# A change to a kernel

A Trainium2 kernel in raw Bass. Each change is traced through the code before it is run; then its result is given, and at the end why.

## The inputs

From the reference program:

~~~python
kernel_name = 'mk_adj_preln_d1_adj_128_a03a24'
_drawn_inputs = setup_inputs
def setup_inputs(seed: int = 0):
    np.random.seed(seed)
    _w = jnp.asarray
    def _rec_inputs():
        import jax
        import jax.numpy as jnp
        _gk = jax.random.key(seed)
        x = -0.000929 + 1 * jax.random.normal(jax.random.fold_in(_gk, 1), (8192, 128), jnp.float32)
        _a = jax.random.bernoulli(jax.random.fold_in(_gk, 2), 0.000976562, (8192, 8192))
        _a = jnp.logical_or(_a, jnp.eye(8192, dtype=bool))
        _af = _a.astype(jnp.float32)
        _af = _af * jax.random.uniform(jax.random.fold_in(_gk, 3), (8192, 8192), jnp.float32, 0.05, 1e+09)
        adj = _af
        return x, adj
    x, adj = _rec_inputs()
    def _L0_gnn_setup():
        import jax, jax.numpy as jnp
        import numpy as np
        N, F_IN, F_OUT, H = (8192, 128, 128, 4)
        NEG = -1000000000.0
        key = jax.random.key(seed)
        k1, k2, k3, k4, k5 = jax.random.split(key, 5)
        x = jax.random.normal(k1, (N, F_IN), dtype=jnp.float32)
        edge = jax.random.uniform(k2, (N, N)) < 0.05
        mask = jnp.where(edge, 0.0, NEG).astype(jnp.float32)
        def xavier(k, shape, fan_in, fan_out):
            lim = float(np.sqrt(6.0 / (fan_in + fan_out)))
            return jax.random.uniform(k, shape, minval=-lim, maxval=lim, dtype=jnp.float32)
        W = xavier(k3, (H, F_IN, F_OUT), F_IN, F_OUT)
        a_src = xavier(k4, (H, F_OUT), F_OUT, 1)
        a_tgt = xavier(k5, (H, F_OUT), F_OUT, 1)
        return {'x': x, 'mask': mask, 'W': W, 'a_src': a_src, 'a_tgt': a_tgt}
    _L0_gnn_all = _L0_gnn_setup()
    _L0_gnn_in = {k: v for k, v in _L0_gnn_all.items() if k in ('W', 'a_src', 'a_tgt', )}
    del _L0_gnn_all
    return {
        "x": x,
        "adj": adj,
        "L0_gnn_W": _L0_gnn_in["W"],
        "L0_gnn_a_src": _L0_gnn_in["a_src"],
        "L0_gnn_a_tgt": _L0_gnn_in["a_tgt"],
    }
def setup_inputs(seed=0):
    import zlib
    import numpy as np
    out = dict(_drawn_inputs(seed))
    spreads = {}
    factors = {}
    for name, (base, spread) in spreads.items():
        noise = np.random.default_rng([zlib.crc32(name.encode()), seed]).standard_normal(out[name].shape)
        drawn = base * np.exp(spread * noise) if base else spread * noise
        out[name] = jnp.asarray(drawn.astype(out[name].dtype))
    for name, factor in factors.items():
        out[name] = (out[name] * factor).astype(out[name].dtype)
    return out
~~~

## The kernel

This version passes the check below. Parts that the changes do not touch are left out, as marked.

~~~python
from contextlib import ExitStack
import concourse.bass as bass
from concourse import mybir
P = 128
F32 = mybir.dt.float32
I32 = mybir.dt.int32
U32 = mybir.dt.uint32
ALU = mybir.AluOpType
ACT = mybir.ActivationFunctionType
AX = mybir.AxisListType
EPS = 1e-5
SLOPE = 0.2
KAPPA = 2.0 ** -5
GAP = 16.5 / KAPPA
UNDERFLOW = 105.0
ROUNDING = 2.0 ** -22
class Arena:
    def __init__(self, tensor, start=0):
        self.tensor, self.at = tensor, start
    def take(self, dims, dt=F32):
        words = 1
        for d in dims:
# ... lines 23 to 33 left out
def gat_kernel(nc, x, adj, W, a_src, a_tgt, out):
    N, F = x.shape
    H, _, O = W.shape
    NT = N // P
    CH = 8
    NC = NT // CH
    assert F == P and O == P and H * O == 512 and NT % (2 * CH) == 0
    with ExitStack() as ctx:
        def sb(name, shape, dt=F32):
            return ctx.enter_context(nc.sbuf_tensor(name, shape, dt))
        c = dict(N=N, F=F, H=H, O=O, NT=NT, CH=CH, NC=NC)
        c["w_sb"] = sb("w_sb", [P, H, O])
        c["wst"] = sb("wst", [P, 2 * H])
        c["ident"] = sb("ident", [P, P])
        c["ones"] = sb("ones", [P, P])
        c["mean"] = sb("mean", [P, NT])
        c["rstd"] = sb("rstd", [P, NT])
        c["nmr"] = sb("nmr", [P, NT])
        c["flag"] = sb("flag", [1, 1], I32)
        c["arena"] = sb("arena", [P, 52200])
# ... lines 54 to 57 left out
        c["psum"] = [ctx.enter_context(nc.psum_tensor(f"ps{b}", [P, 1024], F32)) for b in range(4)]
        peaked_path(nc, ctx, c, W, a_src, a_tgt)
        dense_path(nc, ctx, c)
def peaked_path(nc, ctx, c, W, a_src, a_tgt):
    N, F, H, O, NT = (c[k] for k in ("N", "F", "H", "O", "NT"))
    w_sb, wst, ident, ones, mean, rstd, nmr, flag = (
        c[k] for k in ("w_sb", "wst", "ident", "ones", "mean", "rstd", "nmr", "flag"))
    x_t, out_t, adj_r = (c[k] for k in ("x_t", "out_t", "adj_r"))
    NP = 4
    PT = NT // NP
    G = 8
    RT = NT // G
    RC = RT * P
    NQ = 3
    WIDE = NQ * P
    FULL = NT // NQ
    STRIPS = FULL + 1
    BODY = 3
    RING = 12
    AHEAD = RING - G
    LEAD = 3
    CHUNKS = NQ * G
    assert FULL * NQ + 1 == NT and FULL % BODY == 0 and BODY * G % RING == 0
    F1 = F + 1
    def sem(name):
        return ctx.enter_context(nc.semaphore(name))
    sums = nc.dram_tensor("sums", [N + P, F], F32).ap()
    sums_t = sums.rearrange("(t p) f -> p t f", p=P)
    sums_rows = sums.rearrange("(p t) f -> p (t f)", p=P)
    ZERO = (N + P) // P * F // 13
    A = Arena(c["arena"])
# ... lines 89 to 95 left out
    first = A.take([1])
    cert = A.take([BODY, NQ, G + 1])
    hist = A.take([NT, G + 1])
# ... lines 99 to 101 left out
    base = A.take([NQ])
# ... lines 103 to 108 left out
    zero = rows.rearrange("p i q f -> p (i q f)")[:, 0:ZERO]
# ... lines 110 to 112 left out
    wsq = A.take([2 * H])
    flag_f = A.take([1])
    half = A.take([NT])
    var = A.take([NT])
    B = Arena(c["arena"], S0 + (RING - 1) * RT * WIDE)
    a_bc = B.take([2, H, O])
    a_w = B.take([2, H, O])
    stats = B.take([NT, 6])
    assert B.at <= S0 + RING * RT * WIDE
    D = Arena(c["arena"], S0)
    BT = 4
# ... lines 124 to 138 left out
    s_w = sem("weights_landed")
    s_x = [sem(f"x{i}_landed") for i in range(NP)]
    s_ones = sem("ones_set")
    s_ident = sem("ident_set")
    s_zero = sem("zero_set")
    s_const = sem("constants_set")
    s_cleared = sem("sums_cleared")
    s_weight = sem("weights_of_columns")
    s_first = sem("least_weight_of_later")
    s_set = sem("setup_vector")
    s_sqrt = sem("setup_sqrt")
    s_stat = sem("layernorm_statistics")
    f_in = [sem(f"slot{n}_landed") for n in range(RING)]
    f_turn = sem("chunk_turned")
    f_exp = sem("chunk_exped")
    f_kept = sem("cert_kept")
    f_h = sem("h_tile")
# ... lines 156 to 159 left out
    f_nb = sem("bias_ready")
    f_up = sem("place_in_range")
# ... lines 162 to 171 left out
    f_added = sem("summands_added")
# ... lines 173 to 186 left out
    g_d = sem("check_vector")
    g_n = sem("check_norms")
    g_b = sem("check_turned")
    def number(g, i):
        return g * BODY + i
    def former_of(g, i):
        return (g, i - 1) if i else (g - 1, BODY - 1)
    def latter_of(g, i):
        return (g, i + 1) if i + 1 < BODY else (g + 1, 0)
    def known(g):
        return isinstance(g, int)
    def first_strip(g, i):
        return known(g) and number(g, i) == 0
    def last_strip(g, i):
        return known(g) and number(g, i) == FULL
    def subs(g, i):
        return 1 if last_strip(g, i) else NQ
    def strips_of(engine, body):
        for i in range(BODY):
            body(0, i)
        with engine.Fori(1, FULL // BODY - 1) as g:
            for i in range(BODY):
                body(g, i)
        for i in range(BODY):
            body(FULL // BODY - 1, i)
        body(FULL // BODY, 0)
    def slot(i, r):
        return (i * G + r) % RING
    def landed(g, i, r):
        return g * (16 * BODY * G // RING) + 16 * ((i * G + r) // RING + 1)
    def piece(i, r, nq):
        return ring[:, slot(i, r), 0:RT * nq * P].rearrange("p (t j) -> p t j", t=RT)
    def acc_of(nq):
        return acc[:, 0:RT * nq * P].rearrange("p (t j) -> p t j", t=RT)
    def order(nq):
        if nq == 1:
            return [(r, 0) for r in range(G)]
        return [(r, q) for q in range(nq) for r in range(LEAD)] + [(r, q) for r in range(LEAD, G) for q in range(nq)]
    def at(Q, n):
        return Q * CHUNKS + n
    def turned_before(Q, r):
        old = r - AHEAD if r >= AHEAD else r - AHEAD + G
        last = max(n for n, (rr, _) in enumerate(order(NQ)) if rr == old)
        return at(Q - (1 if r >= AHEAD else 2), last + 1)
    def added_before(engine, g, i):
        if not known(g) or number(g, i) > 1:
            engine.wait_ge(f_added, (number(g, i) - 1) * (NQ * 16))
    def tail_of(engine, body):
        with engine.Fori(0, G // 2 - 1) as kk:
            body(kk, True)
        body(G // 2 - 1, False)
    IDX_AT, SUM_AT, COPY_AT = 11, 16, 18
    NB = 2 * RT // BT
    STORED = 16 * (RT // BT)
    CHECKS = 20
    with nc.Block() as block:
        @block.sync
        def _(sp):
            sp.dma_start(w_sb[:, :, :], W.rearrange("h f o -> f h o")).then_inc(s_w, 16)
            sp.dma_start(a_bc[:, 0], a_src.partition_broadcast(P)).then_inc(s_w, 16)
            sp.dma_start(a_bc[:, 1], a_tgt.partition_broadcast(P)).then_inc(s_w, 16)
            for i in range(NP):
                sp.dma_start(h[:, i * PT:(i + 1) * PT, 0:F], x_t[:, i * PT:(i + 1) * PT, :]).then_inc(s_x[i], 16)
            sp.wait_ge(s_zero, 1)
            sp.dma_start(sums_rows, zero.unsqueeze(1).to_broadcast([P, 13, ZERO])).then_inc(s_cleared, 16)
            def strip(g, i):
                nq, Q = subs(g, i), number(g, i)
                for r in range(G):
                    if not (known(g) and Q * G + r < RING):
                        sp.wait_ge(f_turn, turned_before(Q, r))
                    elif slot(i, r) == RING - 1:
                        sp.wait_ge(s_set, 3)
                        sp.wait_ge(s_stat, 1)
                    cols = bass.ds(Q * WIDE, nq * P)
                    sp.dma_start(piece(i, r, nq), adj_r[r, :, :, cols]).then_inc(f_in[slot(i, r)], 16)
            strips_of(sp, strip)
            sp.wait_ge(f_turn, NT * G)
            for q in range(2):
                sp.dma_start(x_rows[:, q], x_t[:, q * RT:(q + 1) * RT, :]).then_inc(t_x[q], 16)
            sp.wait_ge(f_added, NT * 16)
            for k in range(G):
                sp.dma_start(agg[:, k * RT:(k + 1) * RT, :], sums_t[:, k * RT:(k + 1) * RT, :]).then_inc(t_agg[k], 16)
            def tail(kk, more):
                for q in range(2):
                    for b in range(RT // BT):
                        sp.wait_ge(t_o, (kk * 2 + q) * (RT // BT) + b + 1)
                        sp.dma_start(out_t[:, bass.ds((kk * 2 + q) * RT + b * BT, BT), :],
                                     osb[:, q, b * BT:(b + 1) * BT]).then_inc(t_out[q], 16)
                    if more:
                        sp.dma_start(x_rows[:, q], x_t[:, bass.ds((kk * 2 + q + 2) * RT, RT), :]).then_inc(t_x[q], 16)
            tail_of(sp, tail)
            for q in range(2):
                sp.wait_ge(t_out[q], STORED * (G // 2 + 1))
        @block.gpsimd
        def _(pool):
            pool.memset(zero, 0.0).then_inc(s_zero, 1)
            pool.memset(ones[:, :], 1.0).then_inc(s_ones, 1)
            pool.wait_ge(s_ones, 1)
            pool.affine_select(ident[:, :], ones[:, :], pattern=[[-1, P]], compare_op=ALU.is_equal,
                               fill=0.0, base=0, channel_multiplier=1).then_inc(s_ident, 1)
            pool.iota(place, [[1, RT], [RT, P]], 0, 0, allow_small_or_imprecise_dtypes=True)
            pool.iota(range_at, [[RC, G]], 0, 0, allow_small_or_imprecise_dtypes=True)
            pool.iota(first, [[0, 1]], -P // 2, 1, allow_small_or_imprecise_dtypes=True)
            pool.iota(dummy, [[0, 1]], N, 1, allow_small_or_imprecise_dtypes=True).then_inc(s_const, 1)
            pool.sem_inc(f_kept, BODY)
            pool.sem_inc(t_s1, 2)
            pool.sem_inc(t_out[0], STORED)
            pool.sem_inc(t_out[1], STORED)
            def former(g, i):
                nq, Q = subs(g, i), number(g, i)
                pool.wait_ge(f_exp, at(Q, nq * G) + 2)
                pool.tensor_copy(hist[:, bass.ds(Q * NQ, nq), :], cert[:, i, 0:nq, :]).then_inc(f_kept, 1)
                pool.wait_ge(f_rows, Q + 1)
                pool.wait_ge(f_target, Q + 1)
                for q in range(nq):
                    if not (first_strip(g, i) and q == 0):
                        pool.wait_ge(f_added, (Q * NQ + q) * 16)
                    pool.sem_inc(w_pool, 1)
                    pool.indirect_dma_start(sums, bass.IndirectOffsetOnAxis(target[:, i, q:q + 1], 0), rows[:, i, q, 0:F],
                                            None, compute_op=ALU.add).then_inc(f_added, 16)
            def strip(g, i):
                if not first_strip(g, i):
                    former(*former_of(g, i))
            pool.wait_ge(s_cleared, 16)
            strips_of(pool, strip)
            former(FULL // BODY, 0)
            def tail(kk, more):
                for b in range(NB):
                    n = kk * NB + b
                    pool.wait_ge(t_m, (n + 1) * (BT // 2) + 2)
                    pool.wait_ge(t_s1, n + 1)
                    pool.tensor_tensor(s2[:, b % 2], v[:, b, :, 0:2, :], v[:, b, :, 2:4, :], ALU.add).then_inc(t_s2, 1)
                    pool.wait_ge(t_s2, n + NB + 1)
                    pool.tensor_tensor(s1[:, b], s2[:, b % 2, :, 0, :], s2[:, b % 2, :, 1, :], ALU.add).then_inc(t_s1, 1)
            tail_of(pool, tail)
        @block.tensor
        def _(pe):
            def turn_maxima(g, i, q):
                nq, s = subs(g, i), number(g, i) * NQ + q
                pe.wait_ge(f_max, s + 1)
                if not (first_strip(g, i) and q == 0):
                    pe.wait_ge(f_up, s)
                for u in range(RT):
                    mm = pe.transpose(cells_ps[:, u * P:(u + 1) * P], acc_of(nq)[:, u, q * P:(q + 1) * P], ident[:, :])
                mm.then_inc(f_mt, 1)
            def turn_idx(g, i):
                pe.wait_ge(f_idx, number(g, i) + 1)
                for q in range(subs(g, i)):
                    mm = pe.transpose(idx_ps[:, q, :], idx[:, i, q:q + 1].to_broadcast([P, P]), ident[:, :])
                mm.then_inc(f_idt, 1)
            def sum_same(g, i):
                Q = number(g, i)
                pe.wait_ge(f_same, Q + 1)
                if not first_strip(g, i):
                    pe.wait_ge(f_rows, Q)
                for q in range(subs(g, i)):
                    mm = pe.matmul(sum_ps[:, q, :], same[:, q, :],
                                   h[:, bass.ds(Q * NQ + q, 1), :].rearrange("p t f -> p (t f)"),
                                   start=True, stop=True)
                mm.then_inc(f_sum, 1)
            def strip(g, i):
                nq, Q = subs(g, i), number(g, i)
                chunks = order(nq)
                turn_maxima(g, i, 0)
                for n, (r, q) in enumerate(chunks):
                    if nq > 1 and n % LEAD == 0 and 0 < n // LEAD < nq:
                        turn_maxima(g, i, n // LEAD)
                    pe.wait_ge(f_exp, at(Q, n) + 1)
                    if q == 0:
                        pe.wait_ge(f_in[slot(i, r)], landed(g, i, r))
                    for m in range(RT):
                        mm = pe.transpose(turned_ps[n % 2][:, m, :], piece(i, r, nq)[:, m, q * P:(q + 1) * P], ident[:, :])
                    mm.then_inc(f_turn, 1)
                    if not first_strip(g, i):
                        if n == min(IDX_AT, nq * G - 3):
                            turn_idx(*former_of(g, i))
                        if n == min(SUM_AT, nq * G - 1):
                            sum_same(*former_of(g, i))
            def turn_sums(k):
                pe.wait_ge(t_agg[k], 16)
                for m in range(RT):
                    mm = pe.transpose(agg_ps[k % 2][:, m * P:(m + 1) * P], agg[:, k * RT + m, :], ident[:, :])
                mm.then_inc(t_turn, 1)
            def tail(k):
                pe.wait_ge(t_stage, k + 1)
                for m in range(0, RT, 2):
                    pe.wait_ge(t_v, (k * RT + m) // 2 + 1)
                    for i in range(2):
                        mm = pe.matmul(proj_ps[m // 2 % 2][:, i * H * O:(i + 1) * H * O],
                                       stage[:, k % 2, (m + i) * P:(m + i + 1) * P],
                                       w_sb[:, :, :].rearrange("f h o -> f (h o)"), start=True, stop=True)
                    mm.then_inc(t_p, 1)
                if k + 2 < G:
                    turn_sums(k + 2)
            pe.wait_ge(s_ident, 1)
            pe.wait_ge(f_h, NT)
            strips_of(pe, strip)
            turn_idx(FULL // BODY, 0)
            sum_same(FULL // BODY, 0)
            pe.wait_ge(f_exp, NT * G + 2)
            pe.wait_ge(g_d, 1)
            pe.matmul(proj_ps[1][:, 512:512 + 2 * H], ones[:, :], wsq[:, :], start=True, stop=True).then_inc(g_n, 1)
            pe.wait_ge(g_d, CHECKS - 2)
            pe.transpose(proj_ps[1][0:1, 0:P], bad[:, 0:1], ident[:, :]).then_inc(g_b, 1)
            pe.wait_ge(f_rows, STRIPS)
            pe.wait_ge(f_target, STRIPS)
            turn_sums(0)
            turn_sums(1)
            pe.wait_ge(g_d, CHECKS)
            for k in range(G):
                tail(k)
        @block.scalar
        def _(act):
            def strip(g, i):
                nq, Q = subs(g, i), number(g, i)
                seen = set()
                for n, (r, q) in enumerate(order(nq)):
                    if q not in seen:
                        seen.add(q)
                        act.wait_ge(f_nb, Q * NQ + q + 1)
                    act.wait_ge(f_turn, at(Q, n) + 1)
                    act.activation(turned_ps[n % 2], turned_ps[n % 2], ACT.Exp, scale=KAPPA, bias=cert[:, i, q, G:G + 1],
                                   accum_out=cert[:, i, q, r:r + 1]).then_inc(f_exp, 1)
                    if not first_strip(g, i) and n == min(COPY_AT, nq * G - 1):
                        copy_sum(*former_of(g, i))
            def copy_sum(g, i):
                nq = subs(g, i)
                act.wait_ge(f_sum, number(g, i) + 1)
                added_before(act, g, i)
                act.copy(rows[:, i, 0:nq, :], sum_ps[:, 0:nq, :]).then_inc(f_rows, 1)
            def stage_sums(k, q):
                act.wait_ge(t_turn, k + 1)
                act.copy(stage[:, q, :], agg_ps[q][:, :]).then_inc(t_stage, 1)
            def tail(kk, more):
                for w in range(RT):
                    n = kk * RT + w
                    act.wait_ge(t_v, n + 3)
                    act.wait_ge(t_m, n + 1)
                    act.activation(e[:, w % 2], v[:, 2 * w // BT, 2 * w % BT:2 * w % BT + 2], ACT.Exp).then_inc(t_e, 1)
                    act.wait_ge(t_e, n + 1)
                    act.activation(e[:, w % 2], e[:, w % 2], ACT.Relu, scale=-1.0, bias=1.0).then_inc(t_u, 1)
                    if more and w % (RT // 2) == RT // 2 - 1:
                        stage_sums(kk * 2 + w // (RT // 2) + 2, w // (RT // 2))
            act.sem_inc(f_exp, 2)
            act.wait_ge(s_const, 1)
            act.activation(h[:, :, F], first.to_broadcast([P, NT]), ACT.Exp, scale=-1.0).then_inc(s_weight, 1)
            act.wait_ge(s_stat, 3)
            act.activation(half[:, :], var[:, :], ACT.Sqrt).then_inc(s_sqrt, 1)
            act.wait_ge(s_stat, 5)
            with act.Fori(0, NT) as t:
                tile = h[:, bass.ds(t, 1), 0:F].rearrange("p t f -> p (t f)")
                act.activation(tile, tile, ACT.Relu, scale=rstd[:, bass.ds(t, 1)],
                               bias=nmr[:, bass.ds(t, 1)]).then_inc(f_h, 1)
            strips_of(act, strip)
            copy_sum(FULL // BODY, 0)
            stage_sums(0, 0)
            stage_sums(1, 1)
            tail_of(act, tail)
        @block.vector
        def _(dve):
            def piece_max(g, i, r):
                nq, Q = subs(g, i), number(g, i)
                if r == 1:
                    dve.wait_ge(f_in[slot(i, 0)], landed(g, i, 0))
                    dve.wait_ge(f_in[slot(i, 1)], landed(g, i, 1))
                    dve.tensor_tensor(acc_of(nq), piece(i, 0, nq), piece(i, 1, nq), ALU.max).then_inc(f_acc, 1)
                else:
                    dve.wait_ge(f_in[slot(i, r)], landed(g, i, r))
                    dve.wait_ge(f_acc, Q * (G - 2) + r - 1)
                    dve.tensor_tensor(acc_of(nq), acc_of(nq), piece(i, r, nq), ALU.max).then_inc(f_acc, 1)
            def last_max(g, i, q):
                nq, Q = subs(g, i), number(g, i)
                cols = slice(q * P, (q + 1) * P)
                if q == 0:
                    dve.wait_ge(f_in[slot(i, G - 1)], landed(g, i, G - 1))
                    dve.wait_ge(f_acc, (Q + 1) * (G - 2))
                dve.tensor_tensor(acc_of(nq)[:, :, cols], acc_of(nq)[:, :, cols], piece(i, G - 1, nq)[:, :, cols],
                                  ALU.max).then_inc(f_max, 1)
            def column_max(g, i, q):
                Q = number(g, i)
                s = Q * NQ + q
                dve.wait_ge(f_mt, s + 1)
                dve.tensor_reduce(cmx[:, i, q:q + 1], cells_ps[:, :], AX.X, ALU.max).then_inc(f_mx, 1)
                if q == 0:
                    dve.wait_ge(f_kept, Q + 1)
                dve.wait_ge(f_mx, s + 1)
                dve.tensor_scalar(cert[:, i, q, G:G + 1], cmx[:, i, q:q + 1], -KAPPA, None, ALU.mult).then_inc(f_nb, 1)
                dve.scalar_tensor_tensor(cells_ps[:, :], cells_ps[:, :], cmx[:, i, q:q + 1], place,
                                         ALU.is_equal, ALU.mult, accum_out=in_range[:, i, q:q + 1]).then_inc(f_up, 1)
            def find_rows(g, i):
                nq, Q = subs(g, i), number(g, i)
                dve.wait_ge(f_exp, at(Q, nq * G) + 2)
                dve.scalar_tensor_tensor(junk[:, 0:nq, :], cert[:, i, 0:nq, 0:G], 0.5,
                                         range_at.unsqueeze(1).to_broadcast([P, nq, G]),
                                         ALU.is_ge, ALU.mult).then_inc(f_hit, 1)
                dve.wait_ge(f_hit, Q + 1)
                dve.tensor_reduce(base[:, 0:nq], junk[:, 0:nq, :], AX.X, ALU.add).then_inc(f_base, 1)
                dve.wait_ge(f_base, Q + 1)
                dve.wait_ge(f_up, Q * NQ + nq)
                dve.tensor_tensor(found[:, 0:nq], base[:, 0:nq], in_range[:, i, 0:nq], ALU.add).then_inc(f_found, 1)
                dve.wait_ge(f_found, Q + 1)
                dve.tensor_scalar(idx[:, i, 0:nq], found[:, 0:nq], N - 1.0, None, ALU.min).then_inc(f_idx, 1)
            def find_same(g, i):
                nq, Q = subs(g, i), number(g, i)
                dve.wait_ge(f_idt, Q + 1)
                if not first_strip(g, i):
                    dve.wait_ge(f_sum, Q)
                dve.tensor_tensor(same[:, 0:nq, :], idx_ps[:, 0:nq, :],
                                  idx[:, i, 0:nq].unsqueeze(2).to_broadcast([P, nq, P]), ALU.is_equal).then_inc(f_same, 1)
            def find_target(g, i):
                nq, Q = subs(g, i), number(g, i)
                dve.wait_ge(f_rows, Q + 1)
                dve.tensor_scalar(later[:, 0:nq], rows[:, i, 0:nq, F], first, dummy, ALU.is_ge, ALU.mult).then_inc(f_later, 1)
                added_before(dve, g, i)
                dve.wait_ge(f_later, Q + 1)
                dve.tensor_tensor(target[:, i, 0:nq], later[:, 0:nq], idx[:, i, 0:nq], ALU.max).then_inc(f_target, 1)
            def strip(g, i):
                nq = subs(g, i)
                after, before = latter_of(g, i), former_of(g, i)
                last_max(g, i, 0)
                for q in range(nq):
                    if q + 1 < nq:
                        last_max(g, i, q + 1)
                    column_max(g, i, q)
                if not last_strip(g, i):
                    piece_max(*after, 1)
                if not first_strip(g, i):
                    find_rows(*before)
                if not last_strip(g, i):
                    piece_max(*after, 2)
                if not first_strip(g, i):
                    find_same(*before)
                if not last_strip(g, i):
                    piece_max(*after, 3)
                    piece_max(*after, 4)
                if not first_strip(g, i):
                    find_target(*before)
                if not last_strip(g, i):
                    piece_max(*after, 5)
                    piece_max(*after, 6)
            def tail(kk, more, first=False):
                def elu(w):
                    dve.wait_ge(t_u, kk * RT + w + 1)
                    at = 2 * (w % RT)
                    tiles = v[:, at // BT, at % BT:at % BT + 2].rearrange("p t h o -> p (t h o)")
                    dve.scalar_tensor_tensor(tiles, e[:, w % 2].rearrange("p t h o -> p (t h o)"), -1.0, tiles,
                                             ALU.mult, ALU.max).then_inc(t_m, 1)
                def finish(m):
                    back = 1 if m < 0 else 0
                    b = m // BT + back * NB
                    q, at = b * BT // RT, b * BT % RT
                    dve.wait_ge(t_s1, (kk - back) * NB + b + 3)
                    dve.wait_ge(t_x[q], (kk - back + 1) * 16)
                    dve.wait_ge(t_out[q], (kk - back + 1) * STORED)
                    dve.scalar_tensor_tensor(osb[:, q, at:at + BT, :], s1[:, b], 1.0 / H,
                                             x_rows[:, q, at:at + BT, :], ALU.mult, ALU.add).then_inc(t_o, 1)
                for w in range(RT):
                    n = kk * RT + w
                    m = 2 * w
                    if m % BT == 0 and not (first and m < 3 * BT):
                        finish(m - 3 * BT)
                    dve.wait_ge(t_p, n + 1)
                    if m % BT == 0:
                        dve.wait_ge(t_s2, kk * NB + m // BT + 1)
                    dve.tensor_tensor(v[:, m // BT, m % BT:m % BT + 2],
                                      h[:, bass.ds(2 * n, 2), 0:F].unsqueeze(2).to_broadcast([P, 2, H, O]),
                                      proj_ps[w % 2].rearrange("p (t h o) -> p t h o", t=2, h=H), ALU.add).then_inc(t_v, 1)
                    if w > 1 or not first:
                        elu(w - 2)
                if not more:
                    elu(RT - 2)
                    elu(RT - 1)
                    for b in range(NB - 3, NB):
                        finish(b * BT)
            dve.sem_inc(t_v, 2)
            dve.sem_inc(t_m, 2)
            dve.sem_inc(t_s2, NB)
            for i in range(NP):
                dve.wait_ge(s_x[i], 16)
                for t in range(i * PT, (i + 1) * PT):
                    ins = dve.bn_stats(stats[:, t, :], h[:, t, 0:F])
            ins.then_inc(s_set, 1)
            dve.wait_ge(s_set, 1)
            me, qe, mo, qo = (stats[:, :, i] for i in (1, 2, 4, 5))
            dve.tensor_tensor(mean[:, :], me, mo, ALU.add)
            dve.tensor_tensor(half, me, mo, ALU.subtract)
            dve.tensor_tensor(var, qe, qo, ALU.add).then_inc(s_stat, 1)
            dve.wait_ge(s_stat, 1)
            dve.tensor_scalar(mean[:, :], mean[:, :], 0.5, None, ALU.mult)
            dve.tensor_scalar(var, var, 1.0 / F, EPS, ALU.mult, ALU.add)
            dve.scalar_tensor_tensor(half, half, 0.25, half, ALU.mult, ALU.mult).then_inc(s_stat, 1)
            dve.wait_ge(s_stat, 2)
            dve.tensor_tensor(var, var, half, ALU.add).then_inc(s_stat, 1)
            dve.wait_ge(s_const, 1)
            dve.wait_ge(s_weight, 1)
            dve.tensor_scalar(first, h[:, 0, F:F1], 2.5, None, ALU.mult).then_inc(s_first, 1)
            dve.wait_ge(s_w, 48)
            for k in range(2):
                ins = dve.tensor_tensor(a_w[:, k], w_sb[:, :, :], a_bc[:, k], ALU.mult)
            ins.then_inc(s_set, 1)
            dve.wait_ge(s_set, 2)
            dve.tensor_reduce(wst[:, :].rearrange("p (k h) -> p k h", k=2), a_w, AX.X, ALU.add).then_inc(s_set, 1)
            dve.wait_ge(s_set, 3)
            dve.tensor_tensor(wsq, wst[:, :], wst[:, :], ALU.mult).then_inc(g_d, 1)
            dve.wait_ge(s_sqrt, 1)
            dve.reciprocal(rstd[:, :], half).then_inc(s_stat, 1)
            dve.wait_ge(s_stat, 4)
            dve.scalar_tensor_tensor(nmr[:, :], mean[:, :], -1.0, rstd[:, :], ALU.mult, ALU.mult).then_inc(s_stat, 1)
            dve.wait_ge(s_first, 1)
            for r in range(1, G - 1):
                piece_max(0, 0, r)
            strips_of(dve, strip)
            find_rows(FULL // BODY, 0)
            find_same(FULL // BODY, 0)
            find_target(FULL // BODY, 0)
            dve.wait_ge(f_kept, STRIPS + BODY)
            lim, neg, nrm = small[:, 0:1], small[:, 1:2], small[:, 2:3]
            count = [1]
            def done(ins):
                ins.then_inc(g_d, 1)
                count[0] += 1
                dve.wait_ge(g_d, count[0])
            done(dve.tensor_reduce(tot, hist[:, :, 0:G], AX.X, ALU.add))
            done(dve.tensor_scalar(tot, tot, 1.0, None, ALU.not_equal))
# ... lines 611 to 634 left out
def dense_path(nc, ctx, c):
    N, H, O, NT, CH, NC = (c[k] for k in ("N", "H", "O", "NT", "CH", "NC"))
    w_sb, wst, ident, rstd, nmr, flag, x_t, out_t, adj_t = (
        c[k] for k in ("w_sb", "wst", "ident", "rstd", "nmr", "flag", "x_t", "out_t", "adj_t"))
    def sem(name):
        return ctx.enter_context(nc.semaphore(name))
    A = Arena(c["arena"])
# ... lines 642 to 691 left out
    COMB = 4
    FINAL = 4
    def dense(eng, program):
        go = eng.value_load(flag[0:1, 0:1], min_val=0, max_val=1)
        with eng.If(go > 0):
            program(eng)
    def dense_sync(sp):
        sp.dma_start(h, x_t).then_inc(d_h0, 16)
        sp.sem_inc(d_out, 16)
        with sp.Fori(0, NT) as j:
            with sp.Fori(0, NC // 2) as c:
                for b in range(2):
                    n = j * NC + c * 2 + b
                    sp.wait_ge(d_turn, n + 1)
                    sp.dma_start(nat[b].rearrange("p (c j) -> p c j", c=CH),
                                 adj_t[:, bass.ds((c * 2 + b) * CH, CH), bass.ds(j * P, P)]).then_inc(d_nat[b], 16)
        with sp.Fori(0, NT) as t:
            sp.wait_ge(d_fin, t + 1)
            sp.dma_start(xrow, x_t[:, t, :]).then_inc(d_x, 16)
            with sp.Fori(0, NC // 2) as g:
                for b in range(2):
                    n = t * NC + g * 2 + b + S1
                    sp.wait_ge(d_turn, n + 1)
                    sp.dma_start(nat[b], adj_t[:, t, bass.ds((g * 2 + b) * CH * P, CH * P)]).then_inc(d_nat[b], 16)
            sp.wait_ge(d_fin, t + 2)
            sp.dma_start(out_t[:, t, :], fin).then_inc(d_out, 16)
        sp.wait_ge(d_out, (NT + 1) * 16)
    def dense_tensor(pe):
        def turn_h(k):
            pe.wait_ge(d_hc, k + 1)
            pe.transpose(pH, hc, ident[:, :]).then_inc(d_hps, 1)
            pe.wait_ge(d_hT, k + 1)
        def spread_src():
            for hd in range(H):
                mm = pe.matmul(pW[:, hd, :], w_bc[:, hd, :], hT, start=True, stop=True, skip_group_check=True)
            return mm
        def turn_adj(n, b, cycle):
            pe.wait_ge(d_nat[b], (cycle + 1) * 16)
            pe.wait_ge(d_z, n + 1)
            for c in range(CH):
                mm = pe.transpose(pT[b][:, c, :], nat[b][:, c * P:(c + 1) * P], ident[:, :])
            mm.then_inc(d_turn, 1)
        pe.sem_inc(d_turn, 2)
        pe.wait_ge(d_wbc, 1)
        with pe.Fori(0, NT) as t:
            turn_h(t)
            spread_src()
            pe.matmul(pH[:, 0:2 * H], hT, wst[:, :], start=True, stop=True).then_inc(d_small, 1)
        with pe.Fori(0, NT) as j:
            with pe.Fori(0, NC // 2) as c:
# ... lines 742 to 763 left out
    def dense_scalar(act):
        def copy_h(k, t):
            act.copy(hc, h[:, t, :]).then_inc(d_hc, 1)
            act.wait_ge(d_hps, k + 1)
            act.copy(hT, pH).then_inc(d_hT, 1)
            act.wait_ge(d_small, k + 1)
# ... lines 770 to 774 left out
        with act.Fori(0, NT) as j:
            with act.Fori(0, NC) as c:
                n = j * NC + c
                act.wait_ge(d_s, n + 1)
                for hd in range(H):
                    ins = act.activation(z[:, hd], z[:, hd], ACT.Exp, bias=nsmax[:, c, hd:hd + 1],
                                         accum_out=csum[:, c, hd:hd + 1])
                ins.then_inc(d_zfree, 1)
            act.wait_ge(d_comb, j * COMB + 2)
            act.activation(nsmax, nsmax, ACT.Exp).then_inc(d_combe, 1)
# ... lines 785 to 882 left out
        def _(sp):
            dense(sp, dense_sync)
        @block.tensor
        def _(pe):
            dense(pe, dense_tensor)
        @block.scalar
        def _(act):
            dense(act, dense_scalar)
        @block.vector
        def _(dve):
            dense(dve, dense_vector)
_INS = ["x", "adj", "L0_gnn_W", "L0_gnn_a_src", "L0_gnn_a_tgt"]
def kernel(**inputs):
# ... lines 896 to 900 left out
    for name in _INS:
        a = np.ascontiguousarray(inputs[name])
        arrays[f"in_{name}"] = a
        args.append(nc.dram_tensor(f"in_{name}", a.shape, mybir.dt.from_np(a.dtype), kind="ExternalInput").ap())
    shape = inputs["x"].shape
    args.append(nc.dram_tensor("out", shape, F32, kind="ExternalOutput").ap())
# ... lines 907 to 910 left out
~~~

## The check

Each version is built for the chip and then run in the instruction-level simulator with its race detector on. The run must end, and the outputs must be finite and agree with the reference within bounds. A version can fail by a data race, a semaphore race, a deadlock, NaN or inf, wrong values, a read of memory that it has not written, or a refusal by the build. The simulator fills memory that was never written with NaN and refuses most reads of bytes that still belong to an earlier tile. The race detector takes semaphore waits and drains, with what follows from them, as order. Queue order serves between TensorE's matmuls and transposes, except in the row-tile case below; on another engine it does not order a compute instruction's write after an earlier compute instruction's read, whatever the distance. It also counts as data races, when nothing orders them, two engines on one PSUM bank and 32-partition quadrant, reads included; two matmuls from different row tiles of one tiling mode into one bank and quadrant; and two Pool instructions in which different Q7 cores both read or both write the same 16 partitions, the cores being counted from each operand's start partition. A wait on an engine's compute instruction covers its earlier compute instructions. Most reads of SBUF or PSUM bytes last written under another tensor's name are refused, padding included.

## Change 1, to the kernel above

~~~diff
--- before.py
+++ after.py
@@ -70,14 +70,15 @@
     RC = RT * P
     NQ = 3
     WIDE = NQ * P
-    FULL = NT // NQ
-    STRIPS = FULL + 1
     BODY = 3
+    WIDTHS = [1] + [NQ] * 20 + [2, 1]
+    STRIPS = len(WIDTHS)
+    LOOP_END = BODY * 6
     RING = 12
     AHEAD = RING - G
     LEAD = 3
-    CHUNKS = NQ * G
-    assert FULL * NQ + 1 == NT and FULL % BODY == 0 and BODY * G % RING == 0
+    assert sum(WIDTHS) == NT and BODY * G % RING == 0
+    assert all(n == NQ for n in WIDTHS[1:LOOP_END])
     F1 = F + 1
     def sem(name):
         return ctx.enter_context(nc.semaphore(name))
@@ -198,18 +199,19 @@
     def first_strip(g, i):
         return known(g) and number(g, i) == 0
     def last_strip(g, i):
-        return known(g) and number(g, i) == FULL
+        return known(g) and number(g, i) == STRIPS - 1
     def subs(g, i):
-        return 1 if last_strip(g, i) else NQ
+        return WIDTHS[number(g, i)] if known(g) else NQ
+    def sets_to(g, i):
+        return sum(WIDTHS[:number(g, i)]) if known(g) else number(g, i) * NQ - (NQ - WIDTHS[0])
     def strips_of(engine, body):
         for i in range(BODY):
             body(0, i)
-        with engine.Fori(1, FULL // BODY - 1) as g:
+        with engine.Fori(1, LOOP_END // BODY) as g:
             for i in range(BODY):
                 body(g, i)
-        for i in range(BODY):
-            body(FULL // BODY - 1, i)
-        body(FULL // BODY, 0)
+        for Q in range(LOOP_END, STRIPS):
+            body(Q // BODY, Q % BODY)
     def slot(i, r):
         return (i * G + r) % RING
     def landed(g, i, r):
@@ -222,20 +224,21 @@
         if nq == 1:
             return [(r, 0) for r in range(G)]
         return [(r, q) for q in range(nq) for r in range(LEAD)] + [(r, q) for r in range(LEAD, G) for q in range(nq)]
-    def at(Q, n):
-        return Q * CHUNKS + n
-    def turned_before(Q, r):
+    def at(g, i, n):
+        return sets_to(g, i) * G + n
+    def turned_before(g, i, r):
         old = r - AHEAD if r >= AHEAD else r - AHEAD + G
-        last = max(n for n, (rr, _) in enumerate(order(NQ)) if rr == old)
-        return at(Q - (1 if r >= AHEAD else 2), last + 1)
+        prior = former_of(g, i) if r >= AHEAD else former_of(*former_of(g, i))
+        last = max(n for n, (rr, _) in enumerate(order(subs(*prior))) if rr == old)
+        return at(*prior, last + 1)
     def added_before(engine, g, i):
         if not known(g) or number(g, i) > 1:
-            engine.wait_ge(f_added, (number(g, i) - 1) * (NQ * 16))
+            engine.wait_ge(f_added, sets_to(*former_of(g, i)) * 16)
     def tail_of(engine, body):
         with engine.Fori(0, G // 2 - 1) as kk:
             body(kk, True)
         body(G // 2 - 1, False)
-    IDX_AT, SUM_AT, COPY_AT = 11, 16, 18
+    IDX_AT, SUM_AT, COPY_AT = 8, 13, 15
     NB = 2 * RT // BT
     STORED = 16 * (RT // BT)
     CHECKS = 20
@@ -245,20 +248,26 @@
             sp.dma_start(w_sb[:, :, :], W.rearrange("h f o -> f h o")).then_inc(s_w, 16)
             sp.dma_start(a_bc[:, 0], a_src.partition_broadcast(P)).then_inc(s_w, 16)
             sp.dma_start(a_bc[:, 1], a_tgt.partition_broadcast(P)).then_inc(s_w, 16)
-            for i in range(NP):
-                sp.dma_start(h[:, i * PT:(i + 1) * PT, 0:F], x_t[:, i * PT:(i + 1) * PT, :]).then_inc(s_x[i], 16)
-            sp.wait_ge(s_zero, 1)
-            sp.dma_start(sums_rows, zero.unsqueeze(1).to_broadcast([P, 13, ZERO])).then_inc(s_cleared, 16)
+            def load_x():
+                for i in range(NP):
+                    sp.dma_start(h[:, i * PT:(i + 1) * PT, 0:F], x_t[:, i * PT:(i + 1) * PT, :]).then_inc(s_x[i], 16)
+            def clear_sums():
+                sp.wait_ge(s_zero, 1)
+                sp.dma_start(sums_rows, zero.unsqueeze(1).to_broadcast([P, 13, ZERO])).then_inc(s_cleared, 16)
             def strip(g, i):
                 nq, Q = subs(g, i), number(g, i)
                 for r in range(G):
                     if not (known(g) and Q * G + r < RING):
-                        sp.wait_ge(f_turn, turned_before(Q, r))
+                        sp.wait_ge(f_turn, turned_before(g, i, r))
                     elif slot(i, r) == RING - 1:
                         sp.wait_ge(s_set, 3)
                         sp.wait_ge(s_stat, 1)
-                    cols = bass.ds(Q * WIDE, nq * P)
+                    cols = bass.ds(sets_to(g, i) * P, nq * P)
                     sp.dma_start(piece(i, r, nq), adj_r[r, :, :, cols]).then_inc(f_in[slot(i, r)], 16)
+                if known(g) and Q == 0:
+                    load_x()
+                if known(g) and Q == 1:
+                    clear_sums()
             strips_of(sp, strip)
             sp.wait_ge(f_turn, NT * G)
             for q in range(2):
@@ -294,13 +303,13 @@
             pool.sem_inc(t_out[1], STORED)
             def former(g, i):
                 nq, Q = subs(g, i), number(g, i)
-                pool.wait_ge(f_exp, at(Q, nq * G) + 2)
-                pool.tensor_copy(hist[:, bass.ds(Q * NQ, nq), :], cert[:, i, 0:nq, :]).then_inc(f_kept, 1)
+                pool.wait_ge(f_exp, at(g, i, nq * G) + 2)
+                pool.tensor_copy(hist[:, bass.ds(sets_to(g, i), nq), :], cert[:, i, 0:nq, :]).then_inc(f_kept, 1)
                 pool.wait_ge(f_rows, Q + 1)
                 pool.wait_ge(f_target, Q + 1)
                 for q in range(nq):
                     if not (first_strip(g, i) and q == 0):
-                        pool.wait_ge(f_added, (Q * NQ + q) * 16)
+                        pool.wait_ge(f_added, (sets_to(g, i) + q) * 16)
                     pool.sem_inc(w_pool, 1)
                     pool.indirect_dma_start(sums, bass.IndirectOffsetOnAxis(target[:, i, q:q + 1], 0), rows[:, i, q, 0:F],
                                             None, compute_op=ALU.add).then_inc(f_added, 16)
@@ -309,7 +318,7 @@
                     former(*former_of(g, i))
             pool.wait_ge(s_cleared, 16)
             strips_of(pool, strip)
-            former(FULL // BODY, 0)
+            former((STRIPS - 1) // BODY, (STRIPS - 1) % BODY)
             def tail(kk, more):
                 for b in range(NB):
                     n = kk * NB + b
@@ -322,7 +331,7 @@
         @block.tensor
         def _(pe):
             def turn_maxima(g, i, q):
-                nq, s = subs(g, i), number(g, i) * NQ + q
+                nq, s = subs(g, i), sets_to(g, i) + q
                 pe.wait_ge(f_max, s + 1)
                 if not (first_strip(g, i) and q == 0):
                     pe.wait_ge(f_up, s)
@@ -337,11 +346,13 @@
             def sum_same(g, i):
                 Q = number(g, i)
                 pe.wait_ge(f_same, Q + 1)
-                if not first_strip(g, i):
+                if first_strip(g, i):
+                    pe.wait_ge(f_h, NT)
+                else:
                     pe.wait_ge(f_rows, Q)
                 for q in range(subs(g, i)):
                     mm = pe.matmul(sum_ps[:, q, :], same[:, q, :],
-                                   h[:, bass.ds(Q * NQ + q, 1), :].rearrange("p t f -> p (t f)"),
+                                   h[:, bass.ds(sets_to(g, i) + q, 1), :].rearrange("p t f -> p (t f)"),
                                    start=True, stop=True)
                 mm.then_inc(f_sum, 1)
             def strip(g, i):
@@ -349,9 +360,9 @@
                 chunks = order(nq)
                 turn_maxima(g, i, 0)
                 for n, (r, q) in enumerate(chunks):
-                    if nq > 1 and n % LEAD == 0 and 0 < n // LEAD < nq:
-                        turn_maxima(g, i, n // LEAD)
-                    pe.wait_ge(f_exp, at(Q, n) + 1)
+                    if n % LEAD == LEAD - 1 and n // LEAD + 1 < nq:
+                        turn_maxima(g, i, n // LEAD + 1)
+                    pe.wait_ge(f_exp, at(g, i, n) + 1)
                     if q == 0:
                         pe.wait_ge(f_in[slot(i, r)], landed(g, i, r))
                     for m in range(RT):
@@ -379,10 +390,9 @@
                 if k + 2 < G:
                     turn_sums(k + 2)
             pe.wait_ge(s_ident, 1)
-            pe.wait_ge(f_h, NT)
             strips_of(pe, strip)
-            turn_idx(FULL // BODY, 0)
-            sum_same(FULL // BODY, 0)
+            turn_idx((STRIPS - 1) // BODY, (STRIPS - 1) % BODY)
+            sum_same((STRIPS - 1) // BODY, (STRIPS - 1) % BODY)
             pe.wait_ge(f_exp, NT * G + 2)
             pe.wait_ge(g_d, 1)
             pe.matmul(proj_ps[1][:, 512:512 + 2 * H], ones[:, :], wsq[:, :], start=True, stop=True).then_inc(g_n, 1)
@@ -403,12 +413,22 @@
                 for n, (r, q) in enumerate(order(nq)):
                     if q not in seen:
                         seen.add(q)
-                        act.wait_ge(f_nb, Q * NQ + q + 1)
-                    act.wait_ge(f_turn, at(Q, n) + 1)
+                        act.wait_ge(f_nb, sets_to(g, i) + q + 1)
+                    act.wait_ge(f_turn, at(g, i, n) + 1)
                     act.activation(turned_ps[n % 2], turned_ps[n % 2], ACT.Exp, scale=KAPPA, bias=cert[:, i, q, G:G + 1],
                                    accum_out=cert[:, i, q, r:r + 1]).then_inc(f_exp, 1)
                     if not first_strip(g, i) and n == min(COPY_AT, nq * G - 1):
                         copy_sum(*former_of(g, i))
+                if first_strip(g, i):
+                    layer_norm()
+            def layer_norm():
+                act.wait_ge(s_stat, 3)
+                act.activation(half[:, :], var[:, :], ACT.Sqrt).then_inc(s_sqrt, 1)
+                act.wait_ge(s_stat, 5)
+                with act.Fori(0, NT) as t:
+                    tile = h[:, bass.ds(t, 1), 0:F].rearrange("p t f -> p (t f)")
+                    act.activation(tile, tile, ACT.Relu, scale=rstd[:, bass.ds(t, 1)],
+                                   bias=nmr[:, bass.ds(t, 1)]).then_inc(f_h, 1)
             def copy_sum(g, i):
                 nq = subs(g, i)
                 act.wait_ge(f_sum, number(g, i) + 1)
@@ -430,15 +450,8 @@
             act.sem_inc(f_exp, 2)
             act.wait_ge(s_const, 1)
             act.activation(h[:, :, F], first.to_broadcast([P, NT]), ACT.Exp, scale=-1.0).then_inc(s_weight, 1)
-            act.wait_ge(s_stat, 3)
-            act.activation(half[:, :], var[:, :], ACT.Sqrt).then_inc(s_sqrt, 1)
-            act.wait_ge(s_stat, 5)
-            with act.Fori(0, NT) as t:
-                tile = h[:, bass.ds(t, 1), 0:F].rearrange("p t f -> p (t f)")
-                act.activation(tile, tile, ACT.Relu, scale=rstd[:, bass.ds(t, 1)],
-                               bias=nmr[:, bass.ds(t, 1)]).then_inc(f_h, 1)
             strips_of(act, strip)
-            copy_sum(FULL // BODY, 0)
+            copy_sum((STRIPS - 1) // BODY, (STRIPS - 1) % BODY)
             stage_sums(0, 0)
             stage_sums(1, 1)
             tail_of(act, tail)
@@ -464,7 +477,7 @@
                                   ALU.max).then_inc(f_max, 1)
             def column_max(g, i, q):
                 Q = number(g, i)
-                s = Q * NQ + q
+                s = sets_to(g, i) + q
                 dve.wait_ge(f_mt, s + 1)
                 dve.tensor_reduce(cmx[:, i, q:q + 1], cells_ps[:, :], AX.X, ALU.max).then_inc(f_mx, 1)
                 if q == 0:
@@ -475,14 +488,14 @@
                                          ALU.is_equal, ALU.mult, accum_out=in_range[:, i, q:q + 1]).then_inc(f_up, 1)
             def find_rows(g, i):
                 nq, Q = subs(g, i), number(g, i)
-                dve.wait_ge(f_exp, at(Q, nq * G) + 2)
+                dve.wait_ge(f_exp, at(g, i, nq * G) + 2)
                 dve.scalar_tensor_tensor(junk[:, 0:nq, :], cert[:, i, 0:nq, 0:G], 0.5,
                                          range_at.unsqueeze(1).to_broadcast([P, nq, G]),
                                          ALU.is_ge, ALU.mult).then_inc(f_hit, 1)
                 dve.wait_ge(f_hit, Q + 1)
                 dve.tensor_reduce(base[:, 0:nq], junk[:, 0:nq, :], AX.X, ALU.add).then_inc(f_base, 1)
                 dve.wait_ge(f_base, Q + 1)
-                dve.wait_ge(f_up, Q * NQ + nq)
+                dve.wait_ge(f_up, sets_to(g, i) + nq)
                 dve.tensor_tensor(found[:, 0:nq], base[:, 0:nq], in_range[:, i, 0:nq], ALU.add).then_inc(f_found, 1)
                 dve.wait_ge(f_found, Q + 1)
                 dve.tensor_scalar(idx[:, i, 0:nq], found[:, 0:nq], N - 1.0, None, ALU.min).then_inc(f_idx, 1)
@@ -500,6 +513,39 @@
                 added_before(dve, g, i)
                 dve.wait_ge(f_later, Q + 1)
                 dve.tensor_tensor(target[:, i, 0:nq], later[:, 0:nq], idx[:, i, 0:nq], ALU.max).then_inc(f_target, 1)
+            def layer_norm():
+                for i in range(NP):
+                    dve.wait_ge(s_x[i], 16)
+                    for t in range(i * PT, (i + 1) * PT):
+                        ins = dve.bn_stats(stats[:, t, :], h[:, t, 0:F])
+                ins.then_inc(s_set, 1)
+                dve.wait_ge(s_set, 1)
+                me, qe, mo, qo = (stats[:, :, i] for i in (1, 2, 4, 5))
+                dve.tensor_tensor(mean[:, :], me, mo, ALU.add)
+                dve.tensor_tensor(half, me, mo, ALU.subtract)
+                dve.tensor_tensor(var, qe, qo, ALU.add).then_inc(s_stat, 1)
+                dve.wait_ge(s_stat, 1)
+                dve.tensor_scalar(mean[:, :], mean[:, :], 0.5, None, ALU.mult)
+                dve.tensor_scalar(var, var, 1.0 / F, EPS, ALU.mult, ALU.add)
+                dve.scalar_tensor_tensor(half, half, 0.25, half, ALU.mult, ALU.mult).then_inc(s_stat, 1)
+                dve.wait_ge(s_stat, 2)
+                dve.tensor_tensor(var, var, half, ALU.add).then_inc(s_stat, 1)
+                dve.wait_ge(s_const, 1)
+                dve.wait_ge(s_weight, 1)
+                dve.tensor_scalar(first, h[:, 0, F:F1], 2.5, None, ALU.mult).then_inc(s_first, 1)
+                dve.wait_ge(s_w, 48)
+                for k in range(2):
+                    ins = dve.tensor_tensor(a_w[:, k], w_sb[:, :, :], a_bc[:, k], ALU.mult)
+                ins.then_inc(s_set, 1)
+                dve.wait_ge(s_set, 2)
+                dve.tensor_reduce(wst[:, :].rearrange("p (k h) -> p k h", k=2), a_w, AX.X, ALU.add).then_inc(s_set, 1)
+                dve.wait_ge(s_set, 3)
+                dve.tensor_tensor(wsq, wst[:, :], wst[:, :], ALU.mult).then_inc(g_d, 1)
+                dve.wait_ge(s_sqrt, 1)
+                dve.reciprocal(rstd[:, :], half).then_inc(s_stat, 1)
+                dve.wait_ge(s_stat, 4)
+                dve.scalar_tensor_tensor(nmr[:, :], mean[:, :], -1.0, rstd[:, :], ALU.mult, ALU.mult).then_inc(s_stat, 1)
+                dve.wait_ge(s_first, 1)
             def strip(g, i):
                 nq = subs(g, i)
                 after, before = latter_of(g, i), former_of(g, i)
@@ -507,21 +553,23 @@
                 for q in range(nq):
                     if q + 1 < nq:
                         last_max(g, i, q + 1)
+                    if q == nq - 1 and not first_strip(g, i):
+                        find_rows(*before)
                     column_max(g, i, q)
+                if first_strip(g, i):
+                    layer_norm()
                 if not last_strip(g, i):
                     piece_max(*after, 1)
                 if not first_strip(g, i):
-                    find_rows(*before)
+                    find_same(*before)
                 if not last_strip(g, i):
                     piece_max(*after, 2)
-                if not first_strip(g, i):
-                    find_same(*before)
                 if not last_strip(g, i):
                     piece_max(*after, 3)
-                    piece_max(*after, 4)
                 if not first_strip(g, i):
                     find_target(*before)
                 if not last_strip(g, i):
+                    piece_max(*after, 4)
                     piece_max(*after, 5)
                     piece_max(*after, 6)
             def tail(kk, more, first=False):
@@ -561,44 +609,12 @@
             dve.sem_inc(t_v, 2)
             dve.sem_inc(t_m, 2)
             dve.sem_inc(t_s2, NB)
-            for i in range(NP):
-                dve.wait_ge(s_x[i], 16)
-                for t in range(i * PT, (i + 1) * PT):
-                    ins = dve.bn_stats(stats[:, t, :], h[:, t, 0:F])
-            ins.then_inc(s_set, 1)
-            dve.wait_ge(s_set, 1)
-            me, qe, mo, qo = (stats[:, :, i] for i in (1, 2, 4, 5))
-            dve.tensor_tensor(mean[:, :], me, mo, ALU.add)
-            dve.tensor_tensor(half, me, mo, ALU.subtract)
-            dve.tensor_tensor(var, qe, qo, ALU.add).then_inc(s_stat, 1)
-            dve.wait_ge(s_stat, 1)
-            dve.tensor_scalar(mean[:, :], mean[:, :], 0.5, None, ALU.mult)
-            dve.tensor_scalar(var, var, 1.0 / F, EPS, ALU.mult, ALU.add)
-            dve.scalar_tensor_tensor(half, half, 0.25, half, ALU.mult, ALU.mult).then_inc(s_stat, 1)
-            dve.wait_ge(s_stat, 2)
-            dve.tensor_tensor(var, var, half, ALU.add).then_inc(s_stat, 1)
-            dve.wait_ge(s_const, 1)
-            dve.wait_ge(s_weight, 1)
-            dve.tensor_scalar(first, h[:, 0, F:F1], 2.5, None, ALU.mult).then_inc(s_first, 1)
-            dve.wait_ge(s_w, 48)
-            for k in range(2):
-                ins = dve.tensor_tensor(a_w[:, k], w_sb[:, :, :], a_bc[:, k], ALU.mult)
-            ins.then_inc(s_set, 1)
-            dve.wait_ge(s_set, 2)
-            dve.tensor_reduce(wst[:, :].rearrange("p (k h) -> p k h", k=2), a_w, AX.X, ALU.add).then_inc(s_set, 1)
-            dve.wait_ge(s_set, 3)
-            dve.tensor_tensor(wsq, wst[:, :], wst[:, :], ALU.mult).then_inc(g_d, 1)
-            dve.wait_ge(s_sqrt, 1)
-            dve.reciprocal(rstd[:, :], half).then_inc(s_stat, 1)
-            dve.wait_ge(s_stat, 4)
-            dve.scalar_tensor_tensor(nmr[:, :], mean[:, :], -1.0, rstd[:, :], ALU.mult, ALU.mult).then_inc(s_stat, 1)
-            dve.wait_ge(s_first, 1)
             for r in range(1, G - 1):
                 piece_max(0, 0, r)
             strips_of(dve, strip)
-            find_rows(FULL // BODY, 0)
-            find_same(FULL // BODY, 0)
-            find_target(FULL // BODY, 0)
+            find_rows((STRIPS - 1) // BODY, (STRIPS - 1) % BODY)
+            find_same((STRIPS - 1) // BODY, (STRIPS - 1) % BODY)
+            find_target((STRIPS - 1) // BODY, (STRIPS - 1) % BODY)
             dve.wait_ge(f_kept, STRIPS + BODY)
             lim, neg, nrm = small[:, 0:1], small[:, 1:2], small[:, 2:3]
             count = [1]
~~~

### Trace

1. Hunks in order.
- Constants: `WIDTHS = [1] + [NQ]*20 + [2, 1]`, STRIPS 23, LOOP_END 18.
- `last_strip`, `subs`, new `sets_to`; `strips_of` loops g = 1..5, unrolls Q = 18..22.
- `at`, `turned_before`, `added_before` use `sets_to`; IDX_AT, SUM_AT, COPY_AT become 8, 13, 15.
- SP: `load_x` (h, s_x) moves behind strip 0, `clear_sums` (sums, s_zero, s_cleared) behind strip 1.
- Pool: indices of hist, f_exp, f_added; the last `former`.
- PE: `turn_maxima` index and placement (cells_ps, f_max, f_up); f_h wait moves into `sum_same`.
- ACT: `layer_norm` (s_stat, s_sqrt, f_h) moves behind strip 0.
- DVE: indices; `layer_norm` moves into strip 0; `find_rows`, `find_same`, `find_target` move earlier; epilogue calls.

2. Counts. The widths sum to 1+60+2+1 = 64 = NT. `sets_to` for symbolic g is 3Q−2; at Q=3 the known form gives 1+3+3 = 7, equal. `former_of` with symbolic g reaches Q=2, and twice back Q=1: 3−2 = 1 = sum(WIDTHS[:1]), width 3, correct. Q=21 starts at 61, Q=22 at 63. The last strip is (7,1). f_turn ends at 512 = `NT * G`; f_kept ends at 23+3. `landed` is unchanged: for (7,1), r=7 it gives 7·32+16·2 = 256, and piece 183 is the 16th in slot 3, so 256 matches.

3. Does the SP start deadlock? SP issues strip 0 (8 pieces), `load_x`, then strip 1 pieces 8..10; slot 11 waits `s_set >= 3` and `s_stat >= 1`. DVE reaches `layer_norm` after `piece_max(0,0,1..6)`, `last_max`, `column_max`, which need strip 0 pieces, `f_mt` from PE (no f_h wait now) and `f_kept >= 1` from Pool's `sem_inc`, placed before `wait_ge(s_cleared)`. s_set 3 needs s_x, s_w, s_const, s_weight; the last is raised before ACT's strips. `s_sqrt` follows ACT's strip 0, which needs f_nb 1 and f_turn 1..8, all available. No cycle.

4. Does the late `clear_sums` block? It follows strip 1's r=4..7, which wait `turned_before` on strip 0 with `order(1)`: r=4 gives 1, r=7 gives 4. Pool waits on s_cleared before any add. `f_kept >= 4` is first needed at Q=3, `f_added` at Q=2 (`sets_to(Q=1)*16` = 16). None of SP's strip 1 depends on those. Slot reuse: Q=1, r=4 writes slot 0; DVE's read of slot 0 precedes f_max 1, which PE waits on before turn 1, so f_turn covers it. Q=2, r=0 waits at(0, 5) = 5 for slot 4, the same chain.

5. a_bc, a_w and stats sit in slot 11, which strip 0 (slots 0..7) and pieces 8..10 avoid; the slot 11 DMA keeps its waits. `place` is read in `column_max(0,0,0)` now before DVE's `s_const` wait. DVE waits `f_kept >= 1`, given by a bare `sem_inc`, which is no completion signal of the iota. Another chain: PE's `turn_maxima(0,0,0)` waits only on s_ident, raised before the iotas, and on f_max. The removed DVE block carried `dve.wait_ge(s_const, 1)`, and the removed `pe.wait_ge(f_h, NT)` also implied it; both previously preceded the first `column_max`.

6. Following this. Writer: `pool.iota(place, [[1, RT], [RT, P]], ...)`, whose completion is covered by s_const on the fourth iota. Reader: `dve.scalar_tensor_tensor(cells_ps, cells_ps, cmx, place, is_equal, mult, ...)` in strip 0. DVE's waits before it: f_in slots 0..7 (DMAs that SP issues in strip 0 with no wait at all, since `s_zero` moved away), f_acc, f_max via f_mt (PE: s_ident, f_max), f_mx, `f_kept >= 1`. None passes through ACT, the only engine that has waited on s_const by then; f_nb runs from DVE to ACT, not back. The only candidate is `pool.sem_inc(f_kept, BODY)`, issued after the iotas. The Trainium skill, page "PSUM — Partial Sum Buffer", states that a sequencer instruction waits only for earlier instructions to be dispatched, so its increment is no completion signal. That `sem_inc` has no operand and no wait between the iotas and it, and Pool never waits on s_const. So the iota write of `place` and DVE's read are unordered on every schedule: a data race in strip 0. `range_at` and `dummy` are read in strip 1, after `layer_norm`'s s_const wait, and are covered.

7. Moved `turn_maxima`. For nq=3 it now comes at n=2 (q=1) and n=5 (q=2). It waits f_max s+1 and f_up s; DVE's `column_max(q=0)` needs from PE only f_mt of q=0. `column_max(q=1)` precedes `find_rows` and needs f_mt from n=2. For nq=2 (Q=21): n=2 gives q=1, n=5 gives 2 < 2 false. `order(2)` has 16 chunks with q=1 first at n=3. cells_ps stays guarded by f_up.

8. Moved `find_rows(before)` ahead of the last `column_max`. It waits f_exp for all exps of the former strip, which need nothing from DVE's current strip except through `copy_sum`, one strip older. For Q=22 (nq=1) it precedes `column_max(q=0)`; strip 21's exps finish once f_sum of strip 20 is raised, whose f_same came in DVE's strip 21. In Q=1, `find_rows(0)` waits f_exp 10: `at(0,8)+2`, reached. idx[:, i] reuse three strips later is behind f_idt and DVE's own f_target-era waits.

9. IDX 8, SUM 13, COPY 15. In strip Q, PE at n=8 needs f_idx(Q−1), given before `column_max(q=2)`, which needs PE n=5. PE's n=8 turn needs f_exp of n=6, which needs f_nb of q=2, given just after. DVE then runs `piece_max(after,1)`, needing piece (Q+1, r=1): r<4 waits on strip Q−1's turns, done. `find_same` needs f_idt from n=8; `find_target` needs f_rows at ACT n=15. `piece_max(after,4..6)` need turns of r=0..2 of strip Q, at most chunk 9. For Q=21, SUM is 13 and COPY 15 within 16 chunks; for Q=22, 5, 7, 7. No cycle appears.

10. h ordering. `sum_same(0,0)` waits f_h 64; later ones follow on PE. ACT's write of `h[:, :, F]` and the x DMA into `0:F` are disjoint. `first` is overwritten after s_weight. ACT's `layer_norm` writes h after s_stat 5, behind bn_stats. The PSUM bank assignments (lines 124 to 138) and the arena layout are left out and not judged.

11. Weighing. Counts, slots and wait cycles close. The one open fault is step 6: the read of `place` in the first `column_max` lost both the s_const and the f_h chain, leaving only a bare `sem_inc` on f_kept. It arises in strip 0, before anything else. The values would probably be right in time, since the iotas are short, but the detector goes by order. The residual doubt is whether it credits that `sem_inc` with Pool's earlier instructions. The forecast is a data race between the iota on `place` and DVE's read.

Verdict before the run: it fails with a data race (chance of passing: 17 in 100).

### Result

The version failed with a data race.

~~~text
RaceCondition: Single-core race (core 0)
READ(arena) without proper synchronization with prior op WRITE(arena) which is Pool instruction #9, but this READ is only synchronized with Pool instructions through #8.
Prior Instruction I-521 :  PL Iota out=[dt.float32@arena_set+48192:[[52200, 128], [1, 1024]]] pattern=[[1, 8], [8, 128]] base=0 channel_multiplier=0 
Current Instruction I-4707 : DVE TensorScalarPtr out=[dt.float32@ps2_set:[[1024, 128], [1, 1024]], dt.float32@arena_set+49892:[[52200, 128], [1, 1]]] in=[dt.float32@ps2_set:[[1024, 128], [1, 1024]], dt.float32@arena_set+49883:[[52200, 128], [1, 1]], dt.float32@arena_set+48192:[[52200, 128], [1, 1024]]] op0=AluOpType.is_equal reverse0=False op1=AluOpType.mult reverse1=False apply_transpose=False is_tensor_scalar_addr=False is_scalar_tensor_tensor=True is_tensor_tensor_scan=False negate_second_output=False  update:S[place_in_range]++1
~~~

## Trying a fix

Step 6 found this fault. Pool instruction #9, the iota at arena+48192, is `place`; the DVE read I-4707 is `column_max(0, 0, 0)`, covered only through Pool #8. Before `strips_of(dve, strip)`, DVE needs a wait on `s_const`, whose increment covers all four iotas.

~~~diff
--- before.py
+++ after.py
@@ -612,4 +612,5 @@
             for r in range(1, G - 1):
                 piece_max(0, 0, r)
+            dve.wait_ge(s_const, 1)
             strips_of(dve, strip)
             find_rows((STRIPS - 1) // BODY, (STRIPS - 1) % BODY)
~~~

The new wait counts the last iota, so the earlier iota on `place` is ordered before every `column_max`. Pool raises `s_const` without waiting on DVE, so no cycle arises. A hidden risk is `zero`, which lies in `rows`: the late `clear_sums` must read it before `copy_sum(0, 0)`. DVE's wait for strip 2 pieces, queued behind that DMA, precedes `find_same(0, 0)` and likely orders them, as strip 0's pieces did earlier. A pass is expected. Chance of passing: 82 in 100.

The patched version passed the check.

The run confirms that the check finds no other fault once the wait is added. The order of the late `clear_sums` before `copy_sum(0, 0)` also satisfies it, though the added wait has no part in that order. The patched version was not run on a chip. The patch cures the fault. It gives up little: strip 0's first `last_max` and `tensor_reduce` now also follow the iotas, though neither reads `place`. The later `dve.wait_ge(s_const, 1)` inside `layer_norm` has become redundant. No run tested the change's other hunks one by one.

## Why change 1 failed

Before the change, `dve.wait_ge(s_const, 1)` stood in DVE's setup block ahead of all strips, and PE's `pe.wait_ge(f_h, NT)` led to the same semaphore through ACT.

The deciding rule comes from the check: it takes waits and drains, with what follows from them, as order, and a wait on an engine's compute instruction covers its earlier compute instructions. On a chip the read is equally unordered and could see stale `place`; the iota likely finishes first, but that timing is not run.

The trace in hindsight. The forecast before the run was right. Steps 5 and 6 decided it: they listed the waits lost with the moved block and named the pair of instructions that the check reported. The result settles the doubt of step 11: the bare `sem_inc` on `f_kept` is not credited with the iotas. The patched version differs only by the added wait, and its pass supports the counts and the absence of cycles in steps 2 to 4 and 7 to 9, in the simulator. Step 5's placing of `a_bc`, `a_w` and `stats` in slot 11 rested partly on the left-out `ring` definition, and step 8's closing of `idx` reuse was loosely argued. Step 4 asked whether the late `clear_sums` blocks, but not whether its read of `zero`, which lies in `rows`, precedes the first `copy_sum`.

To carry over. When a setup block is moved later in an engine's program, list every semaphore wait inside it and check each read or write that now comes before that wait, such as the read of a constant written by another engine. A bare `sem_inc` issued after the writer, with no wait on the writer's completion and no drain between them, does not stand in for the writer's completion semaphore.
